# A change to a kernel

A Trainium2 kernel in raw Bass. Each change is traced through the code before it is run; then its result is given, and at the end why.

## The inputs

From the reference program:

~~~python
kernel_name = 'mk_rec_standalone_d1_rec_r8_f21417'
_drawn_inputs = setup_inputs
def setup_inputs(seed: int=0):
    np.random.seed(seed)
    _w = jnp.asarray
    def _rec_inputs():
        import jax
        import jax.numpy as jnp
        _rk = jax.random.key(seed)
        r_user_item_matrix = jax.random.uniform(jax.random.fold_in(_rk, 1), (2048, 750), jnp.float32, 0.0, 1)
        r_user_emb = -2.51807e-05 + 0.0199885 * jax.random.normal(jax.random.fold_in(_rk, 2), (2048, 64), jnp.float32)
        return (r_user_item_matrix, r_user_emb)
    r_user_item_matrix, r_user_emb = _rec_inputs()
    def _L0_rec_setup():
        import jax, jax.numpy as jnp
        import numpy as np
        U, I, F, H = (1000, 750, 128, 64)
        key = jax.random.key(seed)
        ks = jax.random.split(key, 7)
        return {'user_item_matrix': jax.random.uniform(ks[0], (U, I), dtype=jnp.float32), 'item_feature_matrix': jax.random.normal(ks[1], (I, F), dtype=jnp.float32), 'user_emb': jax.random.normal(ks[2], (U, H), dtype=jnp.float32) * 0.02, 'feat_w': jax.random.normal(ks[3], (F, H), dtype=jnp.float32) * (1.0 / np.sqrt(F)), 'feat_b': jax.random.normal(ks[4], (H,), dtype=jnp.float32) * 0.01, 'gcn_w': jax.random.normal(ks[5], (H, H), dtype=jnp.float32) * (1.0 / np.sqrt(H)), 'gcn_b': jax.random.normal(ks[6], (H,), dtype=jnp.float32) * 0.01}
    _L0_rec_all = _L0_rec_setup()
    _L0_rec_in = {k: v for k, v in _L0_rec_all.items() if k in ('item_feature_matrix', 'feat_w', 'feat_b', 'gcn_w', 'gcn_b')}
    del _L0_rec_all
    return {'r_user_item_matrix': r_user_item_matrix, 'r_user_emb': r_user_emb, 'L0_rec_item_feature_matrix': _L0_rec_in['item_feature_matrix'], 'L0_rec_feat_w': _L0_rec_in['feat_w'], 'L0_rec_feat_b': _L0_rec_in['feat_b'], 'L0_rec_gcn_w': _L0_rec_in['gcn_w'], 'L0_rec_gcn_b': _L0_rec_in['gcn_b']}
def setup_inputs(seed=0):
    import zlib
    import numpy as np
    out = dict(_drawn_inputs(seed))
    spreads = {}
    factors = {}
    for name, (base, spread) in spreads.items():
        noise = np.random.default_rng([zlib.crc32(name.encode()), seed]).standard_normal(out[name].shape)
        drawn = base * np.exp(spread * noise) if base else spread * noise
        out[name] = jnp.asarray(drawn.astype(out[name].dtype))
    for name, factor in factors.items():
        out[name] = (out[name] * factor).astype(out[name].dtype)
    return out
~~~

## The kernel

This version passes the check below.

~~~python
from contextlib import ExitStack
import concourse.bass as bass
from concourse import mybir
def lightgcn_scores(
    nc: bass.Bass,
    ratings: bass.AP,
    user_emb: bass.AP,
    user_emb_T: bass.AP,
    item_feat_T: bass.AP,
    small: bass.AP,
    scores: bass.AP,
):
    f32, f32r = mybir.dt.float32, mybir.dt.float32r
    ALU, ACT, AX = mybir.AluOpType, mybir.ActivationFunctionType, mybir.AxisListType
    P = 128
    USERS, ITEMS = ratings.shape
    H = user_emb.shape[1]
    TILES = USERS // P
    CHUNKS = 6
    IC = ITEMS // CHUNKS
    HALF = ITEMS // 2
    HPAD = HALF + 1
    UNITS = 4
    UW = USERS // UNITS // 2
    LOADS = [(0, 1), (1, 1)] + [(t, 2) for t in range(2, TILES, 2)]
    NL = len(LOADS)
    STORES = [(t, 1) for t in range(4)] + [(t, 2) for t in range(4, TILES - 2, 2)] + [(t, 1) for t in (TILES - 2, TILES - 1)]
    FLOOR = 1e-8
    R_dram = ratings.rearrange("(p t) i -> p t i", p=P)
    E_dram = user_emb.rearrange("(p t) h -> p t h", p=P)
    Y_dram = scores.rearrange("(p t) i -> p t i", p=P)
    def load_of(tile):
        return next(n for n, (t, k) in enumerate(LOADS) if t <= tile < t + k)
    with ExitStack() as ctx:
        def sb(name, shape, dt=f32):
            return ctx.enter_context(nc.sbuf_tensor(name, shape, dt))
        def sem(name):
            return ctx.enter_context(nc.semaphore(name))
        R = sb("R", [P, TILES, ITEMS])
        RT = sb("RT", [IC, CHUNKS, USERS])
        Y = sb("Y", [P, TILES, ITEMS])
        S = sb("S", [P, small.shape[1]])
        E = sb("E", [P, TILES, H])
        ET = sb("ET", [P, UNITS, UW])
        FT = sb("FT", [P, ITEMS])
        WD = sb("WD", [P, P])
        ident, WW, fwT = S[:, 0:P], S[:, P:2 * P], S[0:H, 2 * P:3 * P]
        gb, fb = S[:, 3 * P:3 * P + 1], S[0:H, 3 * P + 1:3 * P + 2]
        FW = sb("FW", [P, 2 * H])
        X = sb("X", [IC, CHUNKS, H])
        half_neg = sb("half_neg", [P, TILES])
        rsum = sb("rsum", [P, TILES])
        rdeg = sb("rdeg", [P, TILES])
        du = sb("du", [P, TILES])
        duE = sb("duE", [P, TILES, H])
        csum = sb("csum", [IC, CHUNKS, NL])
        cdeg = sb("cdeg", [IC, CHUNKS])
        cdeg1 = sb("cdeg1", [IC, CHUNKS])
        di = sb("di", [IC, CHUNKS])
        diX = sb("diX", [IC, CHUNKS, 2, H])
        DU = sb("DU", [P, UNITS, UW])
        DI = sb("DI", [P, 2, HALF])
        duT = sb("duT", [TILES, P])
        diT = sb("diT", [CHUNKS, IC])
        duET = sb("duET", [P, UNITS, UW])
        AG = sb("AG", [P, 2, HALF])
        us = sb("us", [P, 2, UW])
        vs = sb("vs", [P, 2, HALF])
        UO = sb("UO", [P, UNITS, 2, UW], f32r)
        Vh = sb("Vh", [P, 2, HPAD], f32r)
        Vl = sb("Vl", [P, 2, HPAD], f32r)
        PB = [ctx.enter_context(nc.psum_tensor(f"PB{i}", [P, 2, 512], f32)) for i in range(4)]
        s_load = [sem(f"s_load{n}") for n in range(NL)]
        s_small, s_feat, s_E, s_ET = (sem(f"s_{n}") for n in ("small", "feat", "E", "ET"))
        s_wd0, s_wd, s_exp, s_pads = sem("s_wd0"), sem("s_wd"), sem("s_exp"), sem("s_pads")
        s_fw_mm, s_fw, s_x_mm, s_x = (sem(f"s_{n}") for n in ("fw_mm", "fw", "x_mm", "x"))
        s_rsum, s_rdeg, s_du, s_duE = (sem(f"s_{n}") for n in ("rsum", "rdeg", "du", "duE"))
        s_T, s_RT = sem("s_T"), sem("s_RT")
        s_cdeg, s_di, s_diX = sem("s_cdeg"), sem("s_di"), sem("s_diX")
        s_duT_mm, s_duT, s_du_out, s_DU, s_duET = (sem(f"s_{n}") for n in ("duT_mm", "duT", "du_out", "DU", "duET"))
        s_diT_mm, s_diT, s_di_out, s_DI = (sem(f"s_{n}") for n in ("diT_mm", "diT", "di_out", "DI"))
        s_A, s_AG, s_V = sem("s_A"), sem("s_AG"), sem("s_V")
        s_B, s_us, s_uhi, s_ulo = (sem(f"s_{n}") for n in ("B", "us", "uhi", "ulo"))
        s_vs, s_vhi, s_vlo = (sem(f"s_{n}") for n in ("vs", "vhi", "vlo"))
        s_C, s_Y, s_stored = sem("s_C"), [sem("s_Y0"), sem("s_Y1")], sem("s_stored")
        di_dram = nc.dram_tensor("di_rows", (CHUNKS, IC), f32, kind="Internal").ap()
        du_dram = nc.dram_tensor("du_rows", (TILES, P), f32, kind="Internal").ap()
        block = ctx.enter_context(nc.Block())
        def by(t):
            return t % 2
        TURN = [1, 0] * (TILES // 2)
        def moved(t):
            return TURN[:t + 1].count(TURN[t])
        SCORES = [3, 0, 2] * 4 + [1, 3, 0, 2]
        BETWEEN = [(1, [4, 5]), None, (2, [0, 1, 2]), None, (2, [3, 4, 5]), None,
                   (3, [0, 1]), None, (3, [2, 3]), (3, [4, 5])]
        UNIT_AFTER = {t: q for t, (q, chunks) in enumerate(w or (0, [0]) for w in BETWEEN)
                      if chunks[-1] == CHUNKS - 1}
        @block.sync
        def _(sp):
            sp.dma_start(S[:, :], small).then_inc(s_small, 16)
            for n, (t, k) in enumerate(LOADS):
                sp.dma_start(R[:, t:t + k, :], R_dram[:, t:t + k, :]).then_inc(s_load[n], 16)
                if n == 1:
                    sp.dma_start(E[:, :, :], E_dram).then_inc(s_E, 16)
                    sp.dma_start(FT[:, :], item_feat_T).then_inc(s_feat, 16)
            sp.dma_start(ET[:, :, :], user_emb_T.rearrange("p (q n) -> p q n", q=UNITS)).then_inc(s_ET, 16)
            sp.wait_ge(s_duT, 1)
            sp.dma_start(du_dram, duT[:, :]).then_inc(s_du_out, 16)
            sp.wait_ge(s_du_out, 16)
            by_half = du_dram.rearrange("(q h j) p -> h q (j p)", q=UNITS, h=2)
            for h in range(2):
                sp.dma_start(DU[H * h:H * h + H, :, :],
                             by_half[h:h + 1].to_broadcast([H, UNITS, UW])).then_inc(s_DU, 16)
            for t, k in STORES:
                for e in range(2):
                    if TURN[:t + k].count(e):
                        sp.wait_ge(s_Y[e], TURN[:t + k].count(e))
                sp.dma_start(Y_dram[:, t:t + k, :], Y[:, t:t + k, :]).then_inc(s_stored, 16)
            sp.wait_ge(s_stored, 16 * len(STORES))
        def move_scores(eng, copy, t):
            eng.wait_ge(s_C, t + 1)
            copy(Y[:, t, :].rearrange("p (b i) -> p b i", b=2),
                 PB[SCORES[t]][:, :, 0:HALF]).then_inc(s_Y[TURN[t]], 1)
        @block.scalar
        def _(act):
            for g, (t, k) in enumerate(LOADS):
                for c in range(CHUNKS):
                    act.wait_ge(s_T, CHUNKS * g + c + 1)
                    nc.scalar.activation(RT[:, c, t * P:(t + k) * P], PB[1 + c // 2][0:IC, c % 2, 0:k * P],
                                         ACT.Identity, accum_out=csum[:, c, g:g + 1]).then_inc(s_RT, 1)
            def user_high(q):
                act.wait_ge(s_us, q + 1)
                for h in range(2):
                    rows = slice(H * h, H * h + H)
                    nc.scalar.activation(UO[rows, q, h, :], us[rows, q % 2, :], ACT.Identity,
                                         bias=gb[rows, :]).then_inc(s_uhi, 1)
            act.wait_ge(s_diT, 1)
            act.dma_start(di_dram, diT[:, :]).then_inc(s_di_out, 16)
            act.wait_ge(s_di_out, 16)
            act.dma_start(DI[:, :, :], di_dram.rearrange("(o b c) i -> o b (c i)", o=1, b=2)
                          .to_broadcast([P, 2, HALF])).then_inc(s_DI, 16)
            for b in range(2):
                act.wait_ge(s_vs, b + 1)
                nc.scalar.activation(Vh[:, b, 0:HALF], vs[:, b, :], ACT.Identity, bias=gb[:, :]).then_inc(s_vhi, 1)
            user_high(0)
            for t in range(TILES):
                if TURN[t] == 1:
                    move_scores(act, nc.scalar.copy, t)
                if t in UNIT_AFTER:
                    user_high(UNIT_AFTER[t])
        @block.gpsimd
        def _(pool):
            nc.gpsimd.memset(half_neg[:, :], -0.5).then_inc(s_exp, 1)
            nc.gpsimd.memset(WD[:, :], 0.0).then_inc(s_wd0, 1)
            pool.wait_ge(s_small, 16)
            pool.wait_ge(s_wd0, 1)
            for h in range(2):
                b = slice(H * h, H * h + H)
                nc.gpsimd.tensor_copy(WD[b, b], WW[b, b]).then_inc(s_wd, 1)
            pool.wait_ge(s_wd, 2)
            pool.wait_ge(s_exp, 1)
            pool.wait_ge(s_E, 16)
            for n, (t, k) in enumerate(LOADS):
                pool.wait_ge(s_rdeg, n + 1)
                if n >= 1:
                    pool.wait_ge(s_duE, n)
                nc.gpsimd.tensor_tensor(du[:, t:t + k], rdeg[:, t:t + k], half_neg[:, t:t + k],
                                        ALU.pow).then_inc(s_du, 1)
                pool.wait_ge(s_du, n + 1)
                nc.gpsimd.tensor_tensor(duE[:, t:t + k, :], E[:, t:t + k, :],
                                        du[:, t:t + k].unsqueeze(2).to_broadcast([P, k, H]),
                                        ALU.mult).then_inc(s_duE, 1)
            pool.wait_ge(s_duE, NL)
            pool.wait_ge(s_cdeg, 2)
            nc.gpsimd.tensor_tensor(di[:, :], cdeg1[:, :], half_neg[0:IC, 0:CHUNKS], ALU.pow).then_inc(s_di, 1)
            pool.wait_ge(s_di, 1)
            pool.wait_ge(s_ET, 16)
            pool.wait_ge(s_DU, 32)
            for q in range(UNITS):
                if q >= 1:
                    pool.wait_ge(s_duET, q)
                nc.gpsimd.tensor_tensor(duET[:, q, :], ET[:, q, :], DU[:, q, :], ALU.mult).then_inc(s_duET, 1)
        @block.vector
        def _(dve):
            nc.vector.memset(Vh[:, :, HALF:HPAD].bitcast(f32), 0.0).then_inc(s_pads, 1)
            nc.vector.memset(Vl[:, :, HALF:HPAD].bitcast(f32), 0.0).then_inc(s_pads, 1)
            def degrees(n):
                t, k = LOADS[n]
                dve.wait_ge(s_load[n], 16)
                nc.vector.reduce_sum(rsum[:, t:t + k], R[:, t:t + k, :], AX.X).then_inc(s_rsum, 1)
                dve.wait_ge(s_rsum, n + 1)
                nc.vector.tensor_scalar(rdeg[:, t:t + k], rsum[:, t:t + k], 1.0, FLOOR,
                                        ALU.add, ALU.max).then_inc(s_rdeg, 1)
            degrees(0)
            dve.wait_ge(s_fw_mm, 1)
            nc.vector.tensor_copy(FW[:, :], PB[0][:, 0, 0:2 * H]).then_inc(s_fw, 1)
            degrees(1)
            dve.wait_ge(s_fw, 1)
            dve.wait_ge(s_x_mm, 1)
            nc.vector.tensor_tensor(X[:, :, :], PB[3][0:IC, 1, 0:CHUNKS * H].rearrange("p (c h) -> p c h", c=CHUNKS),
                                    FW[0:IC, H:2 * H].unsqueeze(1).to_broadcast([IC, CHUNKS, H]),
                                    ALU.add).then_inc(s_x, 1)
            for n in range(2, NL):
                degrees(n)
            dve.wait_ge(s_duT_mm, 1)
            nc.vector.tensor_copy(duT[:, :], PB[1][0:TILES, 0, 0:P]).then_inc(s_duT, 1)
            dve.wait_ge(s_RT, NL * CHUNKS)
            nc.vector.reduce_sum(cdeg[:, :], csum[:, :, :], AX.X).then_inc(s_cdeg, 1)
            dve.wait_ge(s_cdeg, 1)
            nc.vector.tensor_scalar(cdeg1[:, :], cdeg[:, :], 1.0, FLOOR, ALU.add, ALU.max).then_inc(s_cdeg, 1)
            dve.wait_ge(s_di, 1)
            dve.wait_ge(s_x, 1)
            for a in range(2):
                nc.vector.tensor_tensor(diX[:, :, a, :], X[:, :, :],
                                        di[:, :].unsqueeze(2).to_broadcast([IC, CHUNKS, H]),
                                        ALU.mult).then_inc(s_diX, 1)
            dve.wait_ge(s_diT_mm, 1)
            nc.vector.tensor_copy(diT[:, :], PB[3][0:CHUNKS, 1, 0:IC]).then_inc(s_diT, 1)
            dve.wait_ge(s_A, 1)
            for b in range(2):
                nc.vector.tensor_copy(AG[:, b, :], PB[0][:, b, 0:HALF]).then_inc(s_AG, 1)
            def user_scaled(q):
                dve.wait_ge(s_B, q + 1)
                if q == 0:
                    dve.wait_ge(s_DU, 32)
                if q >= 2:
                    dve.wait_ge(s_uhi, 2 * q - 2)
                nc.vector.tensor_tensor(us[:, q % 2, :], PB[1][:, q % 2, UW * (q // 2):UW * (q // 2) + UW],
                                        DU[:, q, :], ALU.mult).then_inc(s_us, 1)
            def user_low(q):
                dve.wait_ge(s_us, q + 1)
                for h in range(2):
                    dve.wait_ge(s_uhi, 2 * q + h + 1)
                    rows, other = slice(H * h, H * h + H), slice(H - H * h, 2 * H - H * h)
                    nc.vector.scalar_tensor_tensor(out=UO[other, q, h, :], in0=us[rows, q % 2, :],
                                                   scalar=gb[rows, :], in1=UO[rows, q, h, :].bitcast(f32),
                                                   op0=ALU.add, op1=ALU.subtract).then_inc(s_ulo, 1)
            dve.wait_ge(s_small, 16)
            dve.wait_ge(s_DI, 16)
            for b in range(2):
                dve.wait_ge(s_V, b + 1)
                nc.vector.tensor_tensor(vs[:, b, :], PB[2][:, b, 0:HALF], DI[:, b, :], ALU.mult).then_inc(s_vs, 1)
            for b in range(2):
                dve.wait_ge(s_vhi, b + 1)
                nc.vector.scalar_tensor_tensor(out=Vl[:, b, 0:HALF], in0=vs[:, b, :], scalar=gb[:, :],
                                               in1=Vh[:, b, 0:HALF].bitcast(f32),
                                               op0=ALU.add, op1=ALU.subtract).then_inc(s_vlo, 1)
            user_scaled(0)
            user_low(0)
            for t in range(TILES):
                if TURN[t] == 0:
                    move_scores(dve, nc.vector.tensor_copy, t)
                if t in UNIT_AFTER:
                    user_scaled(UNIT_AFTER[t])
                    user_low(UNIT_AFTER[t])
        @block.tensor
        def _(pe):
            def transposes(g):
                t, k = LOADS[g]
                pe.wait_ge(s_load[g], 16)
                for c in range(CHUNKS):
                    if g >= 1:
                        pe.wait_ge(s_RT, CHUNKS * (g - 1) + c + 1)
                    for j in range(k):
                        last = nc.tensor.transpose(PB[1 + c // 2][0:IC, c % 2, j * P:(j + 1) * P],
                                                   R[:, t + j, c * IC:(c + 1) * IC], ident)
                    last.then_inc(s_T, 1)
            def aggregate(t):
                pe.wait_ge(s_duE, load_of(t + 1) + 1)
                for b in range(2):
                    for h in range(2):
                        last = nc.tensor.matmul(PB[0][H * h:H * h + H, b, 0:HALF], duE[:, t + h, :],
                                                R[:, t + h, b * HALF:(b + 1) * HALF],
                                                start=(t == 0), stop=(t == TILES - 2))
                if t == TILES - 2:
                    last.then_inc(s_A, 1)
            def propagate(q, chunks):
                out = PB[1][:, q % 2, UW * (q // 2):UW * (q // 2) + UW]
                for c in chunks:
                    for h in range(2):
                        u0 = (2 * q + h) * UW
                        nc.tensor.matmul(out[H * h:H * h + H, :], diX[:, c, 0, :], RT[:, c, u0:u0 + UW],
                                         start=(c == 0), stop=False, skip_group_check=True)
                if chunks[-1] == CHUNKS - 1:
                    pe.wait_ge(s_duET, q + 1)
                    nc.tensor.matmul(out, WD[:, :], duET[:, q, :], start=False, stop=True,
                                     skip_group_check=True).then_inc(s_B, 1)
            def score(t):
                q, h, j = t // 4, t // 2 % 2, t % 2
                pe.wait_ge(s_ulo, 2 * q + h + 1)
                if t >= 3 and SCORES[t] in SCORES[:t]:
                    before = t - 1 - SCORES[:t][::-1].index(SCORES[t])
                    pe.wait_ge(s_Y[TURN[before]], moved(before))
                elif t >= 3:
                    pe.wait_ge(s_us, UNITS)
                for b in range(2):
                    for V in (Vh, Vl):
                        if t == 0:
                            pe.wait_ge(s_vhi if V is Vh else s_vlo, b + 1)
                        last = nc.tensor.matmul(PB[SCORES[t]][:, b, 0:HPAD], UO[:, q, h, j * P:(j + 1) * P],
                                                V[:, b, :], start=(V is Vh), stop=(V is Vl))
                last.then_inc(s_C, 1)
            pe.wait_ge(s_small, 16)
            nc.tensor.matmul(PB[0][:, 0, 0:H], fwT, WW[0:H, 0:H], start=True, stop=True)
            nc.tensor.matmul(PB[0][:, 0, H:2 * H], fb.to_broadcast([H, P]), WW[0:H, 0:H], start=True,
                             stop=True).then_inc(s_fw_mm, 1)
            transposes(0)
            transposes(1)
            pe.wait_ge(s_feat, 16)
            pe.wait_ge(s_fw, 1)
            pe.wait_ge(s_RT, 2 * CHUNKS)
            for c in range(CHUNKS):
                last = nc.tensor.matmul(PB[3][0:IC, 1, c * H:(c + 1) * H], FT[:, c * IC:(c + 1) * IC], FW[:, 0:H],
                                        start=True, stop=True)
            last.then_inc(s_x_mm, 1)
            aggregate(0)
            pe.wait_ge(s_x, 1)
            transposes(2)
            transposes(3)
            aggregate(2)
            transposes(4)
            aggregate(4)
            transposes(5)
            transposes(6)
            aggregate(6)
            transposes(7)
            transposes(8)
            aggregate(8)
            pe.wait_ge(s_du, NL)
            pe.wait_ge(s_RT, CHUNKS * (NL - 1) + 1)
            nc.tensor.transpose(PB[1][0:TILES, 0, 0:P], du[:, :], ident).then_inc(s_duT_mm, 1)
            aggregate(10)
            pe.wait_ge(s_di, 1)
            nc.tensor.transpose(PB[3][0:CHUNKS, 1, 0:IC], di[:, :], ident[0:IC, 0:IC]).then_inc(s_diT_mm, 1)
            aggregate(12)
            aggregate(14)
            pe.wait_ge(s_diX, 2)
            for c in range(CHUNKS):
                at = IC * (c % 3)
                nc.tensor.matmul(PB[2][:, c // 3, at:at + IC], diX[:, c, :, :].rearrange("p a h -> p (a h)"),
                                 ident[0:IC, 0:IC], start=(c % 3 == 0), stop=False, is_transpose=True,
                                 skip_group_check=True)
            pe.wait_ge(s_duT, 1)
            pe.wait_ge(s_wd, 2)
            for b in range(2):
                pe.wait_ge(s_AG, b + 1)
                nc.tensor.matmul(PB[2][:, b, 0:HALF], WW[:, :], AG[:, b, :], start=False, stop=True,
                                 skip_group_check=True).then_inc(s_V, 1)
            propagate(0, list(range(CHUNKS)))
            propagate(1, list(range(4)))
            pe.wait_ge(s_diT, 1)
            pe.wait_ge(s_pads, 2)
            for t in range(TILES):
                score(t)
                if t < len(BETWEEN) and BETWEEN[t]:
                    q, chunks = BETWEEN[t]
                    if chunks[0] == 0 and q >= 2:
                        pe.wait_ge(s_us, q - 1)
                    propagate(q, chunks)
def kernel(r_user_item_matrix, r_user_emb, L0_rec_item_feature_matrix, L0_rec_feat_w, L0_rec_feat_b,
           L0_rec_gcn_w, L0_rec_gcn_b):
    import numpy as np
    import concourse.bacc as bacc
    from concourse.bass_utils import run_bass_kernel_spmd
    ratings, emb, feats, feat_w, feat_b, gcn_w, gcn_b = (
        np.asarray(a) for a in (r_user_item_matrix, r_user_emb, L0_rec_item_feature_matrix, L0_rec_feat_w,
                                L0_rec_feat_b, L0_rec_gcn_w, L0_rec_gcn_b))
    users, items = ratings.shape
    hidden = emb.shape[1]
    emb_T = emb.reshape(128, 4, 2, 2, hidden).transpose(2, 4, 1, 3, 0).reshape(2 * hidden, users // 2)
    small = np.zeros((128, 3 * 128 + 2), dtype=ratings.dtype)
    small[:, 0:128] = np.eye(128)
    small[:, 128:256] = np.tile(gcn_w, (2, 2))
    small[0:hidden, 256:384] = feat_w.T
    small[:, 384] = np.tile(gcn_b, 2)
    small[0:hidden, 385] = feat_b
    arrays = {"ratings": ratings, "user_emb": emb, "user_emb_T": emb_T, "item_feat_T": feats.T, "small": small}
    arrays = {name: np.ascontiguousarray(a) for name, a in arrays.items()}
    nc = bacc.Bacc("TRN2", target_bir_lowering=False, num_devices=1)
    args = [nc.dram_tensor(name, a.shape, mybir.dt.from_np(a.dtype), kind="ExternalInput").ap()
            for name, a in arrays.items()]
    out = nc.dram_tensor("scores", (users, items), mybir.dt.float32, kind="ExternalOutput").ap()
    lightgcn_scores(nc, *args, out)
    result = run_bass_kernel_spmd(nc, [arrays], core_ids=[0])
    return result.results[0]["scores"]
~~~

## The check

Each version is built for the chip and then run in the instruction-level simulator with its race detector on. The run must end, and the outputs must be finite and agree with the reference within bounds. A version can fail by a data race, a semaphore race, a deadlock, NaN or inf, wrong values, a read of memory that it has not written, or a refusal by the build. The simulator fills memory that was never written with NaN and refuses most reads of bytes that still belong to an earlier tile.

## Change 1, to the kernel above

~~~diff
--- before.py
+++ after.py
@@ -24,6 +24,8 @@
     UW = USERS // UNITS // 2
     LOADS = [(0, 1), (1, 1)] + [(t, 2) for t in range(2, TILES, 2)]
     NL = len(LOADS)
+    GROUPS = [(0, 1), (1, 1), (2, 2), (4, 2), (6, 2), (8, 4), (12, 2), (14, 2)]
+    NG = len(GROUPS)
     STORES = [(t, 1) for t in range(4)] + [(t, 2) for t in range(4, TILES - 2, 2)] + [(t, 1) for t in (TILES - 2, TILES - 1)]
     FLOOR = 1e-8
     R_dram = ratings.rearrange("(p t) i -> p t i", p=P)
@@ -53,7 +55,7 @@
         rdeg = sb("rdeg", [P, TILES])
         du = sb("du", [P, TILES])
         duE = sb("duE", [P, TILES, H])
-        csum = sb("csum", [IC, CHUNKS, NL])
+        csum = sb("csum", [IC, CHUNKS, NG])
         cdeg = sb("cdeg", [IC, CHUNKS])
         cdeg1 = sb("cdeg1", [IC, CHUNKS])
         di = sb("di", [IC, CHUNKS])
@@ -77,7 +79,8 @@
         s_rsum, s_rdeg, s_du, s_duE = (sem(f"s_{n}") for n in ("rsum", "rdeg", "du", "duE"))
         s_T, s_RT = sem("s_T"), sem("s_RT")
         s_cdeg, s_di, s_diX = sem("s_cdeg"), sem("s_di"), sem("s_diX")
-        s_duT_mm, s_duT, s_du_out, s_DU, s_duET = (sem(f"s_{n}") for n in ("duT_mm", "duT", "du_out", "DU", "duET"))
+        s_duT_mm, s_duT, s_du_out, s_DU0, s_duET = (sem(f"s_{n}") for n in ("duT_mm", "duT", "du_out", "DU0", "duET"))
+        s_DU = sem("s_DU")
         s_diT_mm, s_diT, s_di_out, s_DI = (sem(f"s_{n}") for n in ("diT_mm", "diT", "di_out", "DI"))
         s_A, s_AG, s_V = sem("s_A"), sem("s_AG"), sem("s_V")
         s_B, s_us, s_uhi, s_ulo = (sem(f"s_{n}") for n in ("B", "us", "uhi", "ulo"))
@@ -88,14 +91,12 @@
         block = ctx.enter_context(nc.Block())
         def by(t):
             return t % 2
-        TURN = [1, 0] * (TILES // 2)
+        TURN = [1, 0] * 5 + [1, 1] + [0, 1] * 2
         def moved(t):
             return TURN[:t + 1].count(TURN[t])
         SCORES = [3, 0, 2] * 4 + [1, 3, 0, 2]
-        BETWEEN = [(1, [4, 5]), None, (2, [0, 1, 2]), None, (2, [3, 4, 5]), None,
-                   (3, [0, 1]), None, (3, [2, 3]), (3, [4, 5])]
-        UNIT_AFTER = {t: q for t, (q, chunks) in enumerate(w or (0, [0]) for w in BETWEEN)
-                      if chunks[-1] == CHUNKS - 1}
+        BETWEEN = {3: [(1, [4, 5]), (2, [0, 1, 2, 3])], 7: [(2, [4, 5]), (3, [0, 1, 2, 3])], 9: [(3, [4, 5])]}
+        UNIT_AFTER = {t: q for t, work in BETWEEN.items() for q, chunks in work if chunks[-1] == CHUNKS - 1}
         @block.sync
         def _(sp):
             sp.dma_start(S[:, :], small).then_inc(s_small, 16)
@@ -110,8 +111,12 @@
             sp.wait_ge(s_du_out, 16)
             by_half = du_dram.rearrange("(q h j) p -> h q (j p)", q=UNITS, h=2)
             for h in range(2):
-                sp.dma_start(DU[H * h:H * h + H, :, :],
-                             by_half[h:h + 1].to_broadcast([H, UNITS, UW])).then_inc(s_DU, 16)
+                sp.dma_start(DU[H * h:H * h + H, 0:1, :],
+                             by_half[h:h + 1, 0:1].to_broadcast([H, 1, UW])).then_inc(s_DU0, 16)
+            sp.wait_ge(s_di_out, 16)
+            for h in range(2):
+                sp.dma_start(DU[H * h:H * h + H, 1:UNITS, :],
+                             by_half[h:h + 1, 1:UNITS].to_broadcast([H, UNITS - 1, UW])).then_inc(s_DU, 16)
             for t, k in STORES:
                 for e in range(2):
                     if TURN[:t + k].count(e):
@@ -124,31 +129,17 @@
                  PB[SCORES[t]][:, :, 0:HALF]).then_inc(s_Y[TURN[t]], 1)
         @block.scalar
         def _(act):
-            for g, (t, k) in enumerate(LOADS):
+            for g, (t, k) in enumerate(GROUPS):
                 for c in range(CHUNKS):
                     act.wait_ge(s_T, CHUNKS * g + c + 1)
                     nc.scalar.activation(RT[:, c, t * P:(t + k) * P], PB[1 + c // 2][0:IC, c % 2, 0:k * P],
                                          ACT.Identity, accum_out=csum[:, c, g:g + 1]).then_inc(s_RT, 1)
-            def user_high(q):
-                act.wait_ge(s_us, q + 1)
-                for h in range(2):
-                    rows = slice(H * h, H * h + H)
-                    nc.scalar.activation(UO[rows, q, h, :], us[rows, q % 2, :], ACT.Identity,
-                                         bias=gb[rows, :]).then_inc(s_uhi, 1)
-            act.wait_ge(s_diT, 1)
-            act.dma_start(di_dram, diT[:, :]).then_inc(s_di_out, 16)
-            act.wait_ge(s_di_out, 16)
-            act.dma_start(DI[:, :, :], di_dram.rearrange("(o b c) i -> o b (c i)", o=1, b=2)
-                          .to_broadcast([P, 2, HALF])).then_inc(s_DI, 16)
             for b in range(2):
                 act.wait_ge(s_vs, b + 1)
                 nc.scalar.activation(Vh[:, b, 0:HALF], vs[:, b, :], ACT.Identity, bias=gb[:, :]).then_inc(s_vhi, 1)
-            user_high(0)
             for t in range(TILES):
                 if TURN[t] == 1:
                     move_scores(act, nc.scalar.copy, t)
-                if t in UNIT_AFTER:
-                    user_high(UNIT_AFTER[t])
         @block.gpsimd
         def _(pool):
             nc.gpsimd.memset(half_neg[:, :], -0.5).then_inc(s_exp, 1)
@@ -176,8 +167,10 @@
             nc.gpsimd.tensor_tensor(di[:, :], cdeg1[:, :], half_neg[0:IC, 0:CHUNKS], ALU.pow).then_inc(s_di, 1)
             pool.wait_ge(s_di, 1)
             pool.wait_ge(s_ET, 16)
-            pool.wait_ge(s_DU, 32)
+            pool.wait_ge(s_DU0, 32)
             for q in range(UNITS):
+                if q == 1:
+                    pool.wait_ge(s_DU, 32)
                 if q >= 1:
                     pool.wait_ge(s_duET, q)
                 nc.gpsimd.tensor_tensor(duET[:, q, :], ET[:, q, :], DU[:, q, :], ALU.mult).then_inc(s_duET, 1)
@@ -205,7 +198,7 @@
                 degrees(n)
             dve.wait_ge(s_duT_mm, 1)
             nc.vector.tensor_copy(duT[:, :], PB[1][0:TILES, 0, 0:P]).then_inc(s_duT, 1)
-            dve.wait_ge(s_RT, NL * CHUNKS)
+            dve.wait_ge(s_RT, NG * CHUNKS)
             nc.vector.reduce_sum(cdeg[:, :], csum[:, :, :], AX.X).then_inc(s_cdeg, 1)
             dve.wait_ge(s_cdeg, 1)
             nc.vector.tensor_scalar(cdeg1[:, :], cdeg[:, :], 1.0, FLOOR, ALU.add, ALU.max).then_inc(s_cdeg, 1)
@@ -223,42 +216,47 @@
             def user_scaled(q):
                 dve.wait_ge(s_B, q + 1)
                 if q == 0:
+                    dve.wait_ge(s_DU0, 32)
+                if q == 1:
                     dve.wait_ge(s_DU, 32)
-                if q >= 2:
-                    dve.wait_ge(s_uhi, 2 * q - 2)
                 nc.vector.tensor_tensor(us[:, q % 2, :], PB[1][:, q % 2, UW * (q // 2):UW * (q // 2) + UW],
                                         DU[:, q, :], ALU.mult).then_inc(s_us, 1)
-            def user_low(q):
+            def user_parts(q):
                 dve.wait_ge(s_us, q + 1)
+                nc.vector.tensor_scalar(UO[:, q, :, :], us[:, q % 2, :].unsqueeze(1).to_broadcast([P, 2, UW]),
+                                        gb[:, :], None, ALU.add).then_inc(s_uhi, 1)
+                dve.wait_ge(s_uhi, q + 1)
                 for h in range(2):
-                    dve.wait_ge(s_uhi, 2 * q + h + 1)
                     rows, other = slice(H * h, H * h + H), slice(H - H * h, 2 * H - H * h)
                     nc.vector.scalar_tensor_tensor(out=UO[other, q, h, :], in0=us[rows, q % 2, :],
                                                    scalar=gb[rows, :], in1=UO[rows, q, h, :].bitcast(f32),
                                                    op0=ALU.add, op1=ALU.subtract).then_inc(s_ulo, 1)
+            def item_low(b):
+                dve.wait_ge(s_vhi, b + 1)
+                nc.vector.scalar_tensor_tensor(out=Vl[:, b, 0:HALF], in0=vs[:, b, :], scalar=gb[:, :],
+                                               in1=Vh[:, b, 0:HALF].bitcast(f32),
+                                               op0=ALU.add, op1=ALU.subtract).then_inc(s_vlo, 1)
             dve.wait_ge(s_small, 16)
             dve.wait_ge(s_DI, 16)
             for b in range(2):
                 dve.wait_ge(s_V, b + 1)
                 nc.vector.tensor_tensor(vs[:, b, :], PB[2][:, b, 0:HALF], DI[:, b, :], ALU.mult).then_inc(s_vs, 1)
-            for b in range(2):
-                dve.wait_ge(s_vhi, b + 1)
-                nc.vector.scalar_tensor_tensor(out=Vl[:, b, 0:HALF], in0=vs[:, b, :], scalar=gb[:, :],
-                                               in1=Vh[:, b, 0:HALF].bitcast(f32),
-                                               op0=ALU.add, op1=ALU.subtract).then_inc(s_vlo, 1)
+            item_low(0)
             user_scaled(0)
-            user_low(0)
+            user_parts(0)
+            item_low(1)
             for t in range(TILES):
                 if TURN[t] == 0:
                     move_scores(dve, nc.vector.tensor_copy, t)
                 if t in UNIT_AFTER:
                     user_scaled(UNIT_AFTER[t])
-                    user_low(UNIT_AFTER[t])
+                    user_parts(UNIT_AFTER[t])
         @block.tensor
         def _(pe):
             def transposes(g):
-                t, k = LOADS[g]
-                pe.wait_ge(s_load[g], 16)
+                t, k = GROUPS[g]
+                for n in range(load_of(t), load_of(t + k - 1) + 1):
+                    pe.wait_ge(s_load[n], 16)
                 for c in range(CHUNKS):
                     if g >= 1:
                         pe.wait_ge(s_RT, CHUNKS * (g - 1) + c + 1)
@@ -322,13 +320,12 @@
             transposes(4)
             aggregate(4)
             transposes(5)
+            aggregate(6)
             transposes(6)
-            aggregate(6)
             transposes(7)
-            transposes(8)
             aggregate(8)
             pe.wait_ge(s_du, NL)
-            pe.wait_ge(s_RT, CHUNKS * (NL - 1) + 1)
+            pe.wait_ge(s_RT, CHUNKS * (NG - 1) + 1)
             nc.tensor.transpose(PB[1][0:TILES, 0, 0:P], du[:, :], ident).then_inc(s_duT_mm, 1)
             aggregate(10)
             pe.wait_ge(s_di, 1)
@@ -353,8 +350,7 @@
             pe.wait_ge(s_pads, 2)
             for t in range(TILES):
                 score(t)
-                if t < len(BETWEEN) and BETWEEN[t]:
-                    q, chunks = BETWEEN[t]
+                for q, chunks in BETWEEN.get(t, []):
                     if chunks[0] == 0 and q >= 2:
                         pe.wait_ge(s_us, q - 1)
                     propagate(q, chunks)
~~~

### Trace

1. Hunks in order.
 - Constants: `GROUPS` (8 entries, one of k=4) and `NG = 8` are added beside `LOADS` (`NL = 9`).
 - `csum` becomes `[IC, CHUNKS, NG]`.
 - Semaphores: `s_DU0` is new and `s_DU` is kept.
 - Schedule: `TURN` is rewritten. `BETWEEN` becomes a dict, and `UNIT_AFTER` derives from it.
 - Sync: the `DU` loads split into unit 0 (`s_DU0`) and units 1 to 3 (`s_DU`), with `sp.wait_ge(s_di_out, 16)` between them.
 - Scalar: the loop runs over `GROUPS`; `user_high` and the block that stores `di_dram` and loads `DI` are removed.
 - Gpsimd: waits on `s_DU0`, then on `s_DU` at q == 1.
 - Vector: `s_RT` bound is `NG * CHUNKS`; `user_parts` replaces `user_low`; `item_low` is split out.
 - Tensor: `transposes` uses `GROUPS` and waits for every covered load; the call order and the `s_RT` bound change; the score loop reads the dict.

2. Groups. USERS = 2048, so TILES = 16, and ITEMS = 750 gives IC = 125, HALF = 375. The entries of `GROUPS` have k = 1, 1, 2, 2, 2, 4, 2, 2, summing to 16, contiguous from tile 0. Does k = 4 fit its bank? `PB[1 + c // 2][0:IC, c % 2, 0:k * P]` covers 512 fp32, exactly 2 KiB, one bank. The slice `RT[:, c, 1024:1536]` matches it in size. Closed.

3. Loads for a group. For g = 5, (8,4): `load_of(8)` is entry 5 and `load_of(11)` is entry 6, so both `s_load[5]` and `s_load[6]` are awaited. For g = 0 the loop waits only on entry 0, and for g = 7 it waits on entry 8. Every tile read is covered.

4. Counts of `s_T` and `s_RT`. PE increments `s_T` 6 times per group, 48 in all, and ACT waits up to 6·7+6 = 48. ACT increments `s_RT` 48 times. Vector waits for `NG * CHUNKS` = 48, so `csum` columns 0 to 7 are all written before `reduce_sum`. The `du` transpose into `PB[1]` bank 0 waits for `CHUNKS * (NG - 1) + 1` = 43, which is the evacuation of group 7, chunk 0, the last user of that bank. `transposes(0)` to `transposes(7)` are all called, in order. The bank that holds the X product, `PB[3]` bank 1, is still protected by `pe.wait_ge(s_x, 1)` before `transposes(2)`.

5. Aggregation order. `aggregate(6)` now precedes `transposes(6)`. It waits for `s_duE` at `load_of(7) + 1` = 5, produced by Pool from `rdeg` and `E`, neither of which depends on PE's later transposes. Vector's `degrees(n)` needs only loads, plus the early `s_fw_mm` and `s_x_mm`. No cycle arises there.

6. The split `DU` load. `duT` is stored, `s_du_out` reaches 16, and two unit-0 DMAs bring `s_DU0` to 32. Their shapes agree: `DU[H*h:H*h+H, 0:1, :]` is [64, 1, 256] and the source broadcasts to [H, 1, UW]. Pool waits for the full 32 before q = 0. Next SP reaches `sp.wait_ge(s_di_out, 16)`. Which instruction increments `s_di_out`?

7. In the earlier code the only increment was ACT's `act.dma_start(di_dram, diT[:, :]).then_inc(s_di_out, 16)`. The scalar hunk deletes that line, along with the `DI` DMA that carried `.then_inc(s_DI, 16)`. Could either have moved elsewhere? The added lines on SP hold only the wait and the `DU` DMAs. The Pool additions hold only `s_DU0` and `s_DU` waits. Vector's and PE's additions contain no DMA. The unchanged code between hunks has neither increment, and the hunk line offsets (-9 leaving the scalar hunk and entering the Pool hunk) leave no room for an unshown insertion.

8. Running the engines to their stops.
 - SP: after the unit-0 loads, `s_di_out` is 0 and 16 is needed. It stops; the later `DU` DMAs and all score stores are behind it.
 - Vector: `diX`, `diT` and `AG` finish, then `dve.wait_ge(s_DI, 16)` finds 0. It stops before any `vs` write.
 - ACT: after 48 evacuations, `act.wait_ge(s_vs, 1)` finds 0, because `vs` lies behind Vector's stop.
 - Pool: q = 0 of `duET` completes; at q = 1, `pool.wait_ge(s_DU, 32)` finds 0.
 - PE: `propagate(0, ...)` passes on `s_duET` = 1, the first four chunks of unit 1 follow, `s_diT` = 1 and `s_pads` = 2 pass, then `score(0)` waits for `s_ulo` ≥ 1, whose writer is on Vector.
 No engine can advance another. The Trainium skill's hang page names unsatisfiable semaphore waits as a usual cause of hangs, and this is one.

9. Remaining places, briefly. Does any fault come sooner? `user_parts` drops the wait `s_uhi >= 2 * q - 2`; that guarded `us` against ACT, which no longer reads it. `tensor_scalar` with `gb[:, :]` has a [P, 1] scalar and a step-0 source, both ordinary operands for VectorE. `TURN` has 10 + 2 + 4 = 16 entries, and `BETWEEN` completes unit 1 after score 3, ahead of score 4. All of this sits behind the stopped waits and is never executed. `DI` itself would be unwritten, but its reader never starts.

10. Weighing. Everything up to the `di` hand-off is ordered. The missing producer of `s_di_out` and `s_DI` stops the run on every schedule, before any score is stored. A refusal by the build has no support in the new operands. The forecast is a hang on those two semaphores.

Verdict before the run: it deadlocks (chance of passing: 2 in 100).

### Result

The version deadlocked.

~~~text
DeadlockException: Deadlock detected!
simulate(): machine quiescent with 16 timeline(s) still parked — deadlock:
  Core 0: SP is stuck at I-71 (DMACopy, kernel.py:118): s_di_out (Sem138) is 0 and must be >= 16. Nothing foun
~~~

## Trying a fix

Steps 7 and 8 found this: SP at I-71 needs `s_di_out` (Sem138) at 16 and holds 0, since its incrementing DMA is gone. The message is cut there. A repair must supply that store and the `DI` load; ACT's gap before `s_vs` fits.

~~~diff
--- before.py
+++ after.py
@@ -135,4 +135,9 @@
                     nc.scalar.activation(RT[:, c, t * P:(t + k) * P], PB[1 + c // 2][0:IC, c % 2, 0:k * P],
                                          ACT.Identity, accum_out=csum[:, c, g:g + 1]).then_inc(s_RT, 1)
+            act.wait_ge(s_diT, 1)
+            act.dma_start(di_dram, diT[:, :]).then_inc(s_di_out, 16)
+            act.wait_ge(s_di_out, 16)
+            act.dma_start(DI[:, :, :], di_dram.rearrange("(o b c) i -> o b (c i)", o=1, b=2)
+                          .to_broadcast([P, 2, HALF])).then_inc(s_DI, 16)
             for b in range(2):
                 act.wait_ge(s_vs, b + 1)
~~~

ACT reaches the store after its 48 evacuations; `s_diT` comes from Vector before Vector waits on `s_DI`, so no cycle forms. SP and ACT may both wait on `s_di_out` for 16. The risk is the score loop, now run for the first time: the reused halves of `us` and the `PB[1]` banks. There `s_ulo`, `s_B` and `s_us` order the reuse, so a second fault seems unlikely. Chance of passing: 90 in 100.

The patched version passed the check.

The run confirms that the restored ACT block ends the deadlock and that the score loop passes in the simulator; the patched version was not run on a chip. It cures the fault: both increments have a producer and `DI` is loaded. It gives up the removal of this hand-off from ACT. SP could carry the block instead, between its unit 0 loads of `DU` and its wait; no run tested that, nor any hunk alone.

## Why change 1 failed

The deciding rule comes from the code and the message: a wait for a count above its semaphore's value cannot end if nothing increments that semaphore. Before the change, ACT's block between the evacuations and the `Vh` loop supplied both semaphores. A chip would hang as well, since the code holds no other increment, and the Trainium skill's page on debugging hangs lists unsatisfiable semaphore waits as a cause. That is not run.

The trace in hindsight. Steps 6 to 8 decided it: the new wait, the search for a remaining increment and the stops of the five engines, with SP's stop the one the message prints. Step 9 has a misattribution: "`user_parts` drops the wait `s_uhi >= 2 * q - 2`" is wrong, since that wait stood in `user_scaled`, from which the change removed it. Other recounts hold: 48 evacuations, 43 before the `du` transpose, 16 entries in `TURN`, offset -9 after the scalar hunk. The pass of the patched version also settles, in the simulator, the checks of groups, load waits and operands in steps 2 to 6 and 9, whose lines are otherwise kept.

To carry over. When a change moves work off an engine and deletes a block there, list every `then_inc` in that block and search all engines for waits on those semaphores, including waits that the same change adds. Each such wait must still find enough increments in the code that remains.
